# A change to a kernel

A Trainium2 kernel in Tile for eight cores. Each change is traced through the code before it is run; then its result is given, and at the end why.

## The inputs

From the reference program:

~~~python
kernel_name = 'mk_prb_d1_jaxref_r4_4adf6a'
~~~

The reference program's inputs, by name, type and shape, before any split over the cores:

~~~text
L0_attn_x: bfloat16 [1, 2048, 512]
L0_attn_x_q: bfloat16 [1, 1, 512]
L0_attn_x_k: bfloat16 [1, 1, 512]
L0_attn_x_v: bfloat16 [1, 1, 512]
L0_attn_Wq: bfloat16 [512, 512]
L0_attn_Wk: bfloat16 [512, 512]
L0_attn_Wv: bfloat16 [512, 512]
L0_attn_emb0: bfloat16 [1, 1, 512]
L0_attn_emb1: bfloat16 [1, 1, 512]
L0_ffn_Wr: bfloat16 [64, 512]
L0_ffn_router_bias: bfloat16 [64]
L0_ffn_affinity: bfloat16 [64, 4]
L0_ffn_te_W1: bfloat16 [256, 512]
L0_ffn_te_b1: bfloat16 [256]
L0_ffn_te_W2: bfloat16 [4, 256]
L0_ffn_te_b2: bfloat16 [4]
L0_ffn_Wg: bfloat16 [64, 512, 128]
L0_ffn_Wu: bfloat16 [64, 512, 128]
L0_ffn_Wd: bfloat16 [64, 128, 512]
L0_ffn_Sg: bfloat16 [2, 512, 512]
L0_ffn_Su: bfloat16 [2, 512, 512]
L0_ffn_Sd: bfloat16 [2, 512, 512]
~~~

## The kernel

This version passes the check below. Parts that the changes do not touch are left out, as marked.

~~~python
import numpy as np
import ml_dtypes
import concourse.bass as bass
from concourse import mybir
from concourse.kernels.custom_comms.mesh import (
    tile_mesh_allgather_device,
    tile_mesh_alltoall_device,
)
BF = mybir.dt.bfloat16
F32 = mybir.dt.float32
I32 = mybir.dt.int32
U32 = mybir.dt.uint32
ALU = mybir.AluOpType
ACTF = mybir.ActivationFunctionType
AX = mybir.AxisListType
ALL = [list(range(8))]
NT = 18
CAP = 288
NX = NT - 8
T = 2048
# ... lines 21 to 23 left out
def kernel(tc, ins, outs):
# ... lines 25 to 31 left out
    neg = np.where(p_[None, :] >= p_[:, None], 0.0, -30000.0)
    parts_b = [
        ("ident", np.eye(128)), ("ones", np.ones((128, 128))),
        ("ustr", (p_[:, None] < p_[None, :]).astype(np.float64)), ("neg", neg),
# ... lines 36 to 38 left out
    parts_f = [
        ("b1c", rows((e_ // 8) * 64 * 128 + (e_ % 8) * 128)), ("iotahi", rows((np.arange(8)[:, None] * 64 + np.arange(NT)[None, :]).reshape(-1))), ("dconst", rows((7 - e_ % 8) * 128)),
# ... lines 41 to 44 left out
    def build(parts, dt):
# ... lines 46 to 49 left out
        return off, np.concatenate([a for _, a in parts], 1).astype(dt)
# ... lines 51 to 54 left out
    before_d = nc.inline_tensor(np.repeat((np.arange(8)[None, :] < np.arange(8)[:, None]).astype(np.float64), 128, axis=1).astype(ml_dtypes.bfloat16), name="cst_before")
    own_d = nc.inline_tensor(np.concatenate([np.eye(8), np.eye(8, k=-1)], 1).astype(np.float32), name="cst_own")
    xn_own_d = nc.dram_tensor("xn_own_d", [256, 512], BF)
    ret_d = nc.dram_tensor("ret_d", [8 * CAP, 512], BF)
    xn_all_d = ret_d[0:T, :]
    rcv_d = nc.dram_tensor("rcv_d", [8 * CAP + 128, 512], BF)
    from contextlib import ExitStack
    with ExitStack() as st:
        cst = st.enter_context(tc.tile_pool(name="cst", bufs=1))
        wk = st.enter_context(tc.tile_pool(name="wk", bufs=2))
        ps = st.enter_context(tc.tile_pool(name="ps", bufs=1, space=bass.MemoryType.PSUM))
        def ps1(tag, shape, dt=F32):
            return ps.tile(list(shape), dt, tag=tag, bufs=2 if tag in "Sg" else 1, name="ps" + tag)
        def psS(shape=(128, 512), dt=F32):
            return ps1("S", shape, dt)
        turn = [0]
        def psR(shape=(128, 512), dt=F32):
            turn[0] += 1
            return ps1("Sg"[turn[0] % 2], shape, dt)
        ET = mybir.EngineType
        with tc.manual_schedule():
            def after(dma, ev):
                tc.add_manual_dep(getattr(dma, "ins", dma), getattr(ev, "ins", ev).name, mybir.DependencyInfo(mybir.DependencyClass.Sync, mybir.DependencyReason.DATA), reason="keep the DMA rings short")
            cbt = cst.tile(list(cb.shape), BF, name="cbt")
            cft = cst.tile(list(cf.shape), F32, name="cft")
            B = lambda n: cbt[:, offb[n][0]:offb[n][0] + offb[n][1]]
            C = lambda n: cft[:, offf[n][0]:offf[n][0] + offf[n][1]]
            xo = cst.tile([128, 2, 512], BF, name="xo")
# ... lines 83 to 95 left out
            nc.sync.dma_start(out=xo[:], in_=x[0].rearrange("(i p) d -> p i d", p=128))
            nc.scalar.dma_start(out=cbt[:], in_=cb_d[:, :])
            nc.sync.dma_start(out=Wr_n[:], in_=ins["L0_ffn_Wr"][:, :])
            nc.scalar.dma_start(out=te1_n[:], in_=ins["L0_ffn_te_W1"][:, :].rearrange("(o p) d -> p o d", p=128))
            nc.sync.dma_start(out=te2_n[:], in_=ins["L0_ffn_te_W2"][:, :])
            nc.scalar.dma_start(out=cft[:], in_=cf_d[:, :])
            for ci, c in enumerate("qkv"):
                nc.sync.dma_start(out=mix[:, ci, :], in_=ins["L0_attn_x_" + c][0, 0, :].rearrange("(k p) -> p k", p=128))
            nc.scalar.dma_start(out=b1[:], in_=ins["L0_ffn_te_b1"][:].rearrange("(o p) -> p o", p=128))
            nc.scalar.dma_start(out=b2[:], in_=ins["L0_ffn_te_b2"][:].partition_broadcast(128))
# ... lines 106 to 115 stand in the diff
            nc.gpsimd.memset(warm[:], 0.0)
            nc.scalar.activation(warm[:, 0:1], warm[:, 0:1], ACTF.Gelu)
            bs = cst.tile([128, 2, 6], F32, name="bs")
            mv = cst.tile([128, 2, 2], F32, name="mv")
            for i in range(2):
                nc.vector.bn_stats(bs[:, i, :], xo[:, i, :])
# ... lines 122 to 129 left out
            xn = cst.tile([128, 2, 512], BF, name="xn")
            for i in range(2):
                nc.vector.tensor_scalar(xn[:, i, :], xo[:, i, :], mv[:, i, 0:1], rs[:, i:i + 1], op0=ALU.subtract, op1=ALU.mult)
            xT = cst.tile([128, 4, 256], BF, name="xT")
            pt = ps1("t", [128, 4, 256], BF)
            for k in range(4):
                for i in range(2):
                    nc.tensor.transpose(pt[:, k, i * 128:(i + 1) * 128], xo[:, i, k * 128:(k + 1) * 128], identb)
            nc.scalar.copy(xT[:], pt[:])
            pw = ps1("o", [128, 4, 64], BF)
            for k in range(4):
                nc.tensor.transpose(pw[:, k, :], Wr_n[:, k * 128:(k + 1) * 128], identb[0:64, 0:64])
# ... lines 142 to 144 left out
            pt3 = psS((128, 4, 256), BF)
            for k in range(4):
                for o in range(2):
                    nc.tensor.transpose(pt3[:, k, o * 128:(o + 1) * 128], te1_n[:, o, k * 128:(k + 1) * 128], identb)
            nc.scalar.copy(te1T[:], pt3[:])
            pt4 = ps1("y", [128, 2, 4], BF)
            for o in range(2):
                nc.tensor.transpose(pt4[:, o, :], te2_n[:, o * 128:(o + 1) * 128], identb[0:4, 0:4])
            te2T = cst.tile([128, 2, 4], F32, name="te2T")
            nc.vector.tensor_copy(te2T[:], pt4[:])
            pm = ps1("y", [128, 8])
            for k in range(4):
                for i in range(2):
                    nc.tensor.matmul(pm[:, k:k + 1], xn[:, i, k * 128:(k + 1) * 128], B("ones")[:, 0:1], start=(i == 0), stop=(i == 1))
            for k in range(4):
                nc.tensor.matmul(pm[:, 4 + k:5 + k], xn[:, 1, k * 128:(k + 1) * 128], identb[:, 127:128], start=True, stop=True)
# ... lines 161 to 163 left out
            tile_mesh_allgather_device(tc, xma[:], xms[:], "R p k -> S p R k", replica_groups=ALL)
            nc.sync.dma_start(out=xn_own_d[:, :].rearrange("(i p) d -> p i d", p=128), in_=xn[:])
            after(load_wn("k"), ev_xms)
            nc.sync.dma_start(out=ownm[:], in_=own_d[bass.ds(pid, 1), :].partition_broadcast(128))
            nc.sync.dma_start(out=aff[:].rearrange("p e n -> p (e n)"), in_=ins["L0_ffn_affinity"][:, :].rearrange("e n -> (e n)").partition_broadcast(128))
            nc.sync.dma_start(out=bef[:], in_=before_d[bass.ds(pid, 1), :])
            emb = cst.tile([128, 2, 512], BF, name="emb")
            embh = cst.tile([128, 2, 64], BF, name="embh")
            for i in range(2):
                nc.sync.dma_start(out=emb[:, i, :], in_=ins[f"L0_attn_emb{i}"][0, 0, :].partition_broadcast(128))
                nc.sync.dma_start(out=embh[:, i, :], in_=ins[f"L0_attn_emb{i}"][0, 0, bass.ds(pid * 64, 64)].partition_broadcast(128))
            nc.sync.dma_start(out=rcv_d[8 * CAP:8 * CAP + 128, :], in_=zero[:])
            nc.sync.dma_start(out=ret_d[T:8 * CAP, :].rearrange("(n p) d -> p n d", p=128), in_=zero[:].unsqueeze(1).to_broadcast([128, 8 * CAP // 128 - 16, 512]))
            WgS = cst.tile([128, 2, 8, 4, 128], BF, name="WgS")
            WdS = cst.tile([128, 8, 512], BF, name="WdS")
# ... lines 179 to 181 left out
            def load_w(w, h):
                nmn = ("Wg", "Wu")[w]
                return nc.sync.dma_start(out=WgS[:, w, h * 4:h * 4 + 4].rearrange("p e k f -> p e (k f)"), in_=ins["L0_ffn_" + nmn][bass.ds(pid * 8 + h * 4, 4), :, :].rearrange("e (p k) f -> p e (k f)", k=4))
            def load_d(h):
                return nc.sync.dma_start(out=WdS[:, h * 4:h * 4 + 4], in_=ins["L0_ffn_Wd"][bass.ds(pid * 8 + h * 4, 4), :, :].rearrange("e f d -> f e d"))
            def load_s(tl, nmn, i):
                return nc.sync.dma_start(out=tl[:, i], in_=ins["L0_ffn_" + nmn][i].rearrange("(k p) d -> p k d", p=128))
            tile_mesh_allgather_device(tc, xn_all_d, xn_own_d[:, :], replica_groups=ALL)
            xnT = cst.tile([128, 4, 257], BF, name="xnT")
            pt2 = psR((128, 4, 256), BF)
            for k in range(4):
                for i in range(2):
                    nc.tensor.transpose(pt2[:, k, i * 128:(i + 1) * 128], xn[:, i, k * 128:(k + 1) * 128], identb)
            nc.scalar.copy(xnT[:, :, 1:257], pt2[:])
# ... lines 196 to 199 left out
            def mixin(ci):
                for k in range(4):
                    nc.scalar.activation(inT[:, ci, k, :], D[:, k, :], ACTF.Copy, scale=mixf[:, ci, k:k + 1])
            def mixadd(ci):
                nc.vector.tensor_add(inT[:, ci, :, :], inT[:, ci, :, :], xnT[:, :, 1:257])
            wT = {c: cst.tile([128, 4, 512], BF, name=f"wT{c}") for c in "qkv"}
            def wtrans(c):
                for h in range(2):
                    ptw = psR((128, 2, 512), BF)
                    for k in range(2):
                        for o in range(4):
                            nc.tensor.transpose(ptw[:, k, o * 128:(o + 1) * 128], wn[c][:, o, (2 * h + k) * 128:(2 * h + k + 1) * 128], identb)
                    nc.scalar.copy(wT[c][:, 2 * h:2 * h + 2, :], ptw[:])
            pr = ps1("o", [128, 3, 64])
            for k in range(4):
                nc.tensor.matmul(pr[:, 2, :], B("ones"), WrT[:, k, :], start=(k == 0), stop=(k == 3))
# ... lines 216 to 220 left out
            Lraw = cst.tile([128, 2, 64], F32, name="Lraw")
            nm = cst.tile([128, 2], F32, name="nm")
            nc.vector.tensor_scalar(nm[:], mv[:, :, 0], -1.0, None, op0=ALU.mult)
            for i in range(2):
                tmp = wk.tile([128, 64], F32, name="tmpl")
                nc.vector.scalar_tensor_tensor(tmp[:], cs[:], nm[:, i:i + 1], pr[:, i, :], op0=ALU.mult, op1=ALU.add)
                nc.vector.tensor_scalar(Lraw[:, i, :], tmp[:], rs[:, i:i + 1], None, op0=ALU.mult)
            LBr = cst.tile([128, 2, 64], F32, name="LBr")
            bc2 = lambda ap: ap.unsqueeze(1).to_broadcast([128, 2, 64])
            nc.vector.tensor_tensor(LBr[:], Lraw[:], bc2(rb[:]), op=ALU.add)
            wtrans("q")
            xmT = cst.tile([128, 4], F32, name="xmT")
            nc.vector.tensor_reduce(out=xmT[:], in_=xma[:, :, 0:4].rearrange("p r k -> p k r"), axis=AX.X, op=ALU.add)
# ... lines 234 to 238 left out
            with nc.allow_low_precision("one nonzero term"):
                nc.vector.tensor_reduce(out=xnT[:, :, 0], in_=prv[:], axis=AX.X, op=ALU.add)
            nc.vector.tensor_sub(D[:], xnT[:, :, 0:256], xnT[:, :, 1:257])
            ph = ps1("t", [128, 2])
# ... lines 243 to 247 left out
            for o in range(2):
                nc.scalar.activation(h1[:, o, :], ph[:, o:o + 1].to_broadcast([128, 128]), ACTF.Gelu, bias=b1[:, o:o + 1], scale=1.0 / T)
            pz = ps1("t", [128, 4])
            for o in range(2):
                nc.tensor.matmul(pz[:], h1[:, o, :], te2T[:, o, :], start=(o == 0), stop=(o == 1))
            nc.scalar.activation(warm[:, 1:2], warm[:, 1:2], ACTF.Exp)
# ... lines 254 to 256 left out
            nc.vector.tensor_reduce(out=zm[:, 0:1], in_=z[:], axis=AX.X, op=ALU.max, negate=True)
            nc.scalar.activation(z[:], z[:], ACTF.Exp, bias=zm[:, 0:1], accum_out=zm[:, 1:2])
# ... lines 259 to 261 left out
            nc.vector.reciprocal(zm[:, 2:3], zm[:, 1:2])
            nc.vector.tensor_scalar(z[:], z[:], zm[:, 2:3], 0.5, op0=ALU.mult, op1=ALU.mult)
            dom = cst.tile([128, 64], F32, name="dom")
            nc.vector.tensor_scalar(dom[:], aff[:, :, 0], z[:, 0:1], None, op0=ALU.mult)
            for n in range(1, 4):
                nc.vector.scalar_tensor_tensor(dom[:], aff[:, :, n], z[:, n:n + 1], dom[:], op0=ALU.mult, op1=ALU.add)
            mixadd(0)
# ... lines 269 to 283 stand in the diff
            rep = cst.tile([128, 2, 64], F32, name="rep")
            for i in range(2):
                nc.vector.max(v8[:, i, :], LB[:, i, :])
            nc.vector.memset(v8[:, :, 4:8], 3.0e38)
            for i in range(2):
                nc.vector.match_replace(out=rep[:, i, :], in_to_replace=v8[:, i, :], in_values=LB[:, i, :], imm_value=-3.0e38)
            M = cst.tile([128, 2, 64], BF, name="M")
            nc.vector.tensor_tensor(M[:], LB[:], rep[:], op=ALU.is_gt)
# ... lines 292 to 303 stand in the diff
            pb = ps1("t", [128, 2, 64])
            inc = cst.tile([128, 2, 64], BF, name="inc")
            Mf = M[:].rearrange("p i e -> p (i e)")
            incf = inc[:].rearrange("p i e -> p (i e)")
            nc.vector.tensor_tensor_scan(incf, B("rm64"), Mf, 0.0, op0=ALU.mult, op1=ALU.add)
            rk = cst.tile([128, 3, 64], F32, name="rk")
            nc.vector.tensor_copy(rk[:], pk[:])
            nc.vector.tensor_mul(incf, incf, Mf)
            for w in range(2):
                for r in range(8):
                    nc.tensor.matmul(pb[:, w, :], B("ones")[0:1, :] if w else bef[:, r * 128:(r + 1) * 128], cnt[:, r, :], start=(r == 0), stop=(r == 7))
            mixadd(1)
            qk(1, "k")
# ... lines 317 to 319 left out
            tile_mesh_alltoall_device(tc, A[:], qks[:], "R p S t -> S p R t", replica_groups=ALL)
            loc = cst.tile([128, 64], F32, name="loc")
            nc.vector.tensor_tensor_scan(loc[:], B("rm8"), rk[:, 0, :], 0.0, op0=ALU.mult, op1=ALU.add)
            nc.vector.tensor_sub(loc[:], loc[:], rk[:, 0, :])
            Qp = cst.tile([128, 2, 64], F32, name="Qp")
            nc.vector.tensor_tensor(Qp[:], rk[:, 1:3, :], bc2(loc[:]), op=ALU.add)
            nc.vector.tensor_scalar(Qp[:], Qp[:], 511.0, -256.0, op0=ALU.min, op1=ALU.add)
            def pick(dst, src):
                for i in range(2):
                    for j in range(4):
# ... lines 330 to 336 stand in the diff
            nc.vector.tensor_scalar(nti[:, 1, :], nti[:, 0, :], 7, None, op0=ALU.arith_shift_right)
            ntx = cst.tile([128, 64], F32, name="ntx")
            nc.vector.tensor_scalar(ntx[:], nti[:, 1, :], -1.0, 0.0, op0=ALU.add, op1=ALU.max)
            gr = cst.tile([128, 2, 64], F32, name="gr")
            nc.vector.tensor_tensor(gr[:], rk[:, 1:3, :], bc2(pb[:, 0, :]), op=ALU.add)
            Xi = cst.tile([128, 64], F32, name="Xi")
            nc.vector.tensor_tensor_scan(Xi[:], B("rm8"), ntx[:], 0.0, op0=ALU.mult, op1=ALU.add)
# ... lines 344 to 348 left out
            nc.vector.scalar_tensor_tensor(tt[:], gr[:], 128.0, bc2(dd[:]), op0=ALU.is_ge, op1=ALU.mult)
            nc.vector.tensor_tensor(gr[:], gr[:], bc2(C("b1c")), op=ALU.add)
# ... lines 351 to 353 left out
            pj = w8("pj")
            pick(pj, tt)
            pji = cst.tile([128, 5, 8], I32, name="pji")
# ... lines 357 to 361 left out
            hl = cst.tile([128, 4, 8], F32, name="hl")
            ev_hl = nc.vector.tensor_copy(hl[:], pji[:, 1:5, :])
            v1, ovq = w8("v1"), w8("ovq")
            v2 = hl[:, 3, :]
            nc.vector.tensor_scalar(ovq[:], hl[:, 2, :], CAP - 256.0, 1.0e6, op0=ALU.is_ge, op1=ALU.mult)
            nc.vector.tensor_scalar(v1[:], hl[:, 2, :], 0.0, -2.0, op0=ALU.is_ge, op1=ALU.mult)
            nc.vector.tensor_add(hl[:, 0, :], hl[:, 0, :], ovq[:])
            nc.vector.scalar_tensor_tensor(v1[:], v1[:], 1.0, C("tl1"), op0=ALU.add, op1=ALU.mult)
            hb = cst.tile([128, 4, 8], BF, name="hb")
# ... lines 371 to 376 stand in the diff
                for k in range(4):
                    nc.tensor.matmul(pv_[:], inT[:, 2, k, i * 128:(i + 1) * 128], wT["v"][:, k, :], start=(k == 0), stop=(k == 3))
                nc.scalar.activation(vs[:, i, :], pv_[:], ACTF.Tanh, scale=0.5)
            tile_mesh_alltoall_device(tc, va[:].rearrange("p (r i) f -> p r i f", i=2)[:, :, :, 0:64], vs[:], "R p i (S f) -> S p R i f", replica_groups=ALL)
            shg = cst.tile([128, 8, 256], BF, name="shg", tag="wTk")
            shu = cst.tile([128, 8, 2, 256], BF, name="shu")
            def shared_in(m):
                pg = psR((128, 2, 256))
                for w, tl in ((0, Sg), (1, Su)):
                    for k in range(4):
                        nc.tensor.matmul(pg[:, w, :], tl[:, m // 4, k, (m % 4) * 128:(m % 4 + 1) * 128], xnT[:, k, 1:257], start=(k == 0), stop=(k == 3))
                nc.scalar.activation(shg[:, m, :], pg[:, 0, :], ACTF.Tanh, scale=0.5)
                nc.scalar.copy(shu[:, m], pg[:])
            for m in range(4):
                shared_in(m)
# ... lines 392 to 396 left out
            hoh = cst.tile([128, 8, 8 * NT], BF, name="hoh", tag="bef")
            ptb = ps1("o", [128, 2, 8 * NT])
            b8 = lambda ap, n: ap.unsqueeze(2).to_broadcast([128, 8, n])
            nc.vector.tensor_tensor(oh0[:], B("iota128").unsqueeze(1).to_broadcast([128, 8, 128]), b8(hb[:, 1, :], 128), op=ALU.is_equal)
            nc.vector.tensor_tensor(oh[:, 0], oh0[:], b8(hb[:, 2, :], 128), op=ALU.mult)
            nc.vector.tensor_tensor(oh[:, 1], oh0[:], b8(hb[:, 3, :], 128), op=ALU.mult)
            for c in range(8):
                (nc.gpsimd if c in (1, 3, 5) else nc.vector).tensor_scalar(hoh[:, c, :], C("iotahi"), hl[:, 0, c:c + 1], None, op0=ALU.is_equal)
            for w in range(2):
                for c in range(8):
                    nc.tensor.matmul(ptb[:, w, :], oh[:, w, c, :], hoh[:, c, :], start=(c == 0), stop=(c == 7))
            tb = cst.tile([128, 8, 2, NT], BF, name="tb")
# ... lines 409 to 418 stand in the diff
            nc.vector.tensor_scalar(hold[:], Af, -TH, -0.5, op0=ALU.is_ge, op1=ALU.add)
            nc.vector.tensor_scalar(up[:], Af, TH, -0.5, op0=ALU.is_gt, op1=ALU.add)
            Xo = cst.tile([128, 8, 8], F32, name="Xo")
            nc.vector.tensor_tensor(Xo[:], Xi[:].rearrange("p (c e) -> p e c", c=8), ownm[:, 0:8].unsqueeze(1).to_broadcast([128, 8, 8]), op=ALU.mult)
            Xow = w8("Xow")
            nc.vector.tensor_reduce(out=Xow[:], in_=Xo[:], axis=AX.X, op=ALU.add)
# ... lines 425 to 427 left out
            nc.vector.tensor_reduce(out=tef[:], in_=tec[:], axis=AX.X, op=ALU.add)
            tei = cst.tile([128, NX], I32, name="tei")
            nc.vector.tensor_scalar(tei[:], tef[:], 7.0, None, op0=ALU.min)
            wn_ = lambda n, dt=F32: cst.tile([128, NT], dt, name=n)
            nz = cst.tile([128, 8, NT], F32, name="nz")
            ev_nz = nc.vector.scalar_tensor_tensor(nz[:], rt[:, :, 0, :], 0.0, C("src256").unsqueeze(2).to_broadcast([128, 8, NT]), op0=ALU.not_equal, op1=ALU.mult)
            so, s1, s2, ab = wn_("so"), wn_("s1"), wn_("s2"), wn_("ab")
            nc.vector.tensor_reduce(out=so[:], in_=nz[:].rearrange("p r n -> p n r"), axis=AX.X, op=ALU.add)
            nc.vector.tensor_reduce(out=s1[:], in_=rt[:, :, 0, :].rearrange("p r n -> p n r"), axis=AX.X, op=ALU.add)
            nc.vector.scalar_tensor_tensor(ab[:], s1[:], -1.0, s1[:], op0=ALU.mult, op1=ALU.max)
            nc.vector.tensor_scalar(ab[:], ab[:], -1.0, 0.0, op0=ALU.add, op1=ALU.max)
            gidx, sidx = wn_("gidx", I32), wn_("sidx", I32)
            ev_g = nc.vector.tensor_tensor(gidx[:], ab[:], so[:], op=ALU.add)
            nc.vector.tensor_reduce(out=s2[:], in_=rt[:, :, 1, :].rearrange("p r n -> p n r"), axis=AX.X, op=ALU.add)
            nc.vector.scalar_tensor_tensor(s2[:], so[:], CAP / 256.0, s2[:], op0=ALU.mult, op1=ALU.add)
# ... lines 443 to 450 left out
            for s in range(NT):
                xg = cst.tile([128, 512], BF, name=f"xg{s}")
                ev = nc.gpsimd.indirect_dma_start(out=xg[:], out_offset=None, in_=ret_d[:, :], in_offset=bass.IndirectOffsetOnAxis(ap=gidx[:, s:s + 1], axis=0))
                xgs.append(xg)
                if s == 1:
                    after(load_w(1, 1), ev)
                if s == 3:
                    after(load_d(1), ev)
                if s in (7, 9):
                    after(load_s((Sg, Su)[s == 9], ("Sg", "Su")[s == 9], 1), ev)
                if s in (13, 15):
# ... lines 462 to 511 stand in the diff
            nc.vector.tensor_scalar(hm[:, 1, :], pji[:, 1, :], 6, None, op0=ALU.arith_shift_right)
            nc.vector.tensor_scalar(ovf[:], hm[:, 0, :], float(NT), None, op0=ALU.is_ge)
            nc.vector.tensor_tensor(ovf[:], ovf[:], ovq[:], op=ALU.max)
            nc.vector.tensor_scalar(ovf[:], ovf[:], 1.0, None, op0=ALU.min)
# ... lines 516 to 530 stand in the diff
                nc.vector.memset(mx[:], -3.0e38)
                fbt = cst.tile([128, 1792], BF, name="fbt", tag="wnq")
                ml = cst.tile([128, 16, 65], BF, name="ml", tag="qks")
                fw = fbt[:, 0:1024].rearrange("p (w k f) -> p w k f", w=2, k=4)
                fd = fbt[:, 1024:1536]
                fh = fbt[:, 1536:1792]
                nc.vector.memset(ml[:], 0.0)
                for tt_ in range(16):
                    for c in range(tt_ // 4 + 1):
# ... lines 540 to 546 stand in the diff
                mx1 = cst.tile([128, 16], F32, name="mx1")
                nc.vector.tensor_reduce(out=mx1[:], in_=mx[:], axis=AX.X, op=ALU.max)
                nc.vector.tensor_scalar(ml[:, :, 64], mx1[:], -1.0, None, op0=ALU.mult)
                for tt_ in range(16):
# ... lines 551 to 556 stand in the diff
                fo = cst.tile([128, 2, 64], F32, name="fo")
                nc.vector.tensor_tensor(fL[:], Lraw[:], bc2(dom[:]), op=ALU.add)
                nc.vector.tensor_reduce(out=fn[:, :, 0], in_=fL[:], axis=AX.X, op=ALU.max, negate=True)
                for i in range(2):
                    nc.scalar.activation(fE[:, i, :], fL[:, i, :], ACTF.Exp, bias=fn[:, i, 0:1], accum_out=fn[:, i, 1:2])
                    nc.vector.scalar_tensor_tensor(fE[:, i, :], fE[:, i, :], 1.0, M[:, i, :], op0=ALU.mult, op1=ALU.mult, accum_out=fn[:, i, 2:3])
                nc.vector.scalar_tensor_tensor(fn[:, :, 3], fn[:, :, 1], 1e-8, fn[:, :, 2], op0=ALU.mult, op1=ALU.add)
                nc.vector.reciprocal(fn[:, :, 3], fn[:, :, 3])
                nc.vector.memset(fo[:], 0.0)
                for i in range(2):
                    for j in range(4):
                        c = i * 4 + j
                        nc.vector.scalar_tensor_tensor(fL[:, i, :], inc[:, i, :], float(j + 1), ovf[:, c:c + 1].to_broadcast([128, 64]), op0=ALU.is_equal, op1=ALU.mult)
# ... lines 570 to 572 left out
                with tc.For_i(0, 64) as fe:
                    for w, nmn in ((0, "Wg"), (1, "Wu")):
                        nc.sync.dma_start(out=fw[:, w], in_=ins["L0_ffn_" + nmn][bass.ds(fe, 1), :, :].rearrange("e (k p) f -> p (e k) f", p=128))
                    nc.sync.dma_start(out=fd, in_=ins["L0_ffn_Wd"][bass.ds(fe, 1), :, :].rearrange("e f d -> f (e d)"))
                    pS = psS((128, 2, 256))
                    for w in range(2):
                        for k in range(4):
                            nc.tensor.matmul(pS[:, w, :], fw[:, w, k, :], xnT[:, k, 1:257], start=(k == 0), stop=(k == 3))
                    nc.scalar.activation(ft[:], pS[:, 0, :], ACTF.Tanh, scale=0.5)
                    nc.vector.scalar_tensor_tensor(ft[:], ft[:], 1.0, pS[:, 0, :], op0=ALU.add, op1=ALU.mult)
                    nc.vector.scalar_tensor_tensor(fh, ft[:], 0.5, pS[:, 1, :], op0=ALU.mult, op1=ALU.mult)
                    for i in range(2):
# ... lines 585 to 682 stand in the diff
~~~

## The check

Each version is built for the chip and then run in the instruction-level simulator with its race detector on. The run must end, and the outputs must be finite and agree with the reference within bounds. A version can fail by a data race, a semaphore race, a deadlock, NaN or inf, wrong values, a read of memory that it has not written, or a refusal by the build. The simulator fills memory that was never written with NaN and refuses most reads of bytes that still belong to an earlier tile. Tile gives a tile its slot at its first write; tiles of one tag take their slots in the order in which the code first writes them, while other ready work may be reordered; a deadlock over slots is found when the kernel is built. The race detector takes semaphore waits and drains, with what follows from them, as order. Queue order serves between TensorE's matmuls and transposes, except in the row-tile case below; on another engine it does not order a compute instruction's write after an earlier compute instruction's read, whatever the distance. It also counts as data races, when nothing orders them, two engines on one PSUM bank and 32-partition quadrant, reads included; two matmuls from different row tiles of one tiling mode into one bank and quadrant; and two Pool instructions in which different Q7 cores both read or both write the same 16 partitions, the cores being counted from each operand's start partition. A wait on an engine's compute instruction covers its earlier compute instructions. Most reads of SBUF or PSUM bytes last written under another tensor's name are refused, padding included.

## Change 1, to the kernel above

~~~diff
--- before.py
+++ after.py
@@ -106,10 +106,12 @@
             nc.scalar.dma_start(out=rb[:], in_=ins["L0_ffn_router_bias"][:].partition_broadcast(128))
             load_wn("q")
             kbt = cst.tile([65, T], BF, name="kbt")
+            qb = cst.tile([65, T], BF, name="qb")
             va = cst.tile([128, 16, 65], BF, name="va")
             zero = cst.tile([128, 512], BF, name="zero")
             nc.gpsimd.memset(zero[:], 0.0)
             nc.gpsimd.memset(kbt[64:65, :], 1.0)
+            nc.gpsimd.memset(qb[64:65, :], 0.0)
             nc.gpsimd.memset(va[:, :, 64:65], 1.0)
             identb = B("ident")
             warm = cst.tile([1, 2], F32, name="warm")
@@ -269,15 +271,15 @@
             after(load_wn("v"), ev_z)
             qks = cst.tile([128, 8, 256], BF, name="qks")
             qks4 = qks[:].rearrange("p (m two) t -> p two m t", two=2)
-            def qk(ci, c):
-                for h in range(2):
+            def qk(ci, c, hs=None):
+                for h in (range(2) if hs is None else hs):
                     pq = psR((128, 2, 256))
                     for m in range(2):
                         for k in range(4):
                             nc.tensor.matmul(pq[:, m, :], wT[c][:, k, (2 * h + m) * 128:(2 * h + m + 1) * 128], inT[:, ci, k, :], start=(k == 0), stop=(k == 3))
                     for two in range(2):
                         nc.scalar.copy(qks4[ci * 64:(ci + 1) * 64, two, 2 * h:2 * h + 2], pq[two * 64:(two + 1) * 64])
-            qk(0, "q")
+            qk(0, "q", (0,))
             LB = cst.tile([128, 2, 64], F32, name="LB")
             nc.vector.tensor_tensor(LB[:], LBr[:], bc2(dom[:]), op=ALU.add)
             v8 = cst.tile([128, 2, 8], F32, name="v8")
@@ -292,12 +294,17 @@
             pk = ps1("y", [128, 3, 64])
             for i in range(2):
                 nc.tensor.matmul(pk[:, 0, :], B("ones"), M[:, i, :], start=(i == 0), stop=(i == 1))
+            qk(0, "q", (1,))
             cown = cst.tile([1, 64], BF, name="cown")
             nc.vector.tensor_copy(cown[:], pk[0:1, 0, :])
             embm = cst.tile([128, 512], F32, name="embm")
             base = cst.tile([128, 2, 512], F32, name="base")
             cnt = cst.tile([1, 8, 64], BF, name="cnt")
             tile_mesh_allgather_device(tc, cnt[:], cown[:], "R p e -> S p R e", replica_groups=ALL)
+            nc.gpsimd.tensor_tensor(embm[:], emb[:, 0, :], emb[:, 1, :], op=ALU.add)
+            nc.gpsimd.tensor_scalar(embm[:], embm[:], 0.5, None, op0=ALU.mult)
+            for i in range(2):
+                nc.gpsimd.tensor_tensor(base[:, i, :], embm[:], xo[:, i, :], op=ALU.add)
             nc.tensor.matmul(pk[:, 1, :], B("ustr"), M[:, 0, :], start=True, stop=True)
             nc.tensor.matmul(pk[:, 2, :], B("ones"), M[:, 0, :], start=True, stop=False)
             nc.tensor.matmul(pk[:, 2, :], B("ustr"), M[:, 1, :], start=False, stop=True)
@@ -330,7 +337,6 @@
                         junk = wk.tile([128, 64], F32, name="junk", bufs=4)
                         nc.vector.scalar_tensor_tensor(junk[:], inc[:, i, :], float(j + 1), src[:, i, :], op0=ALU.is_equal, op1=ALU.mult, accum_out=dst[:, i * 4 + j:i * 4 + j + 1])
             w8 = lambda n, dt=F32: cst.tile([128, 8], dt, name=n)
-            mixadd(2)
             nti = cst.tile([128, 2, 64], I32, name="nti")
             ev_cnt = nc.vector.tensor_scalar(nti[:, 0, :], pb[:, 1, :], 127.0, None, op0=ALU.add)
             after(load_s(Sg, "Sg", 0), ev_cnt)
@@ -371,6 +377,7 @@
             nc.vector.tensor_copy(hb[:, 1, :], hl[:, 1, :])
             nc.vector.tensor_copy(hb[:, 2, :], v1[:])
             nc.vector.tensor_copy(hb[:, 3, :], v2)
+            mixadd(2)
             vs = cst.tile([128, 2, 512], BF, name="vs", tag="xT")
             for i in range(2):
                 pv_ = psR()
@@ -409,10 +416,6 @@
             nc.vector.tensor_copy(tb[:].rearrange("p s w n -> p w s n"), ptb[:].rearrange("p w (s n) -> p w s n", s=8))
             rt = cst.tile([128, 8, 2, NT], BF, name="rt")
             tile_mesh_alltoall_device(tc, rt[:].rearrange("p r v n -> p r (v n)"), tb[:].rearrange("p s v n -> p s (v n)"), "R p S f -> S p R f", replica_groups=ALL)
-            nc.gpsimd.tensor_tensor(embm[:], emb[:, 0, :], emb[:, 1, :], op=ALU.add)
-            nc.gpsimd.tensor_scalar(embm[:], embm[:], 0.5, None, op0=ALU.mult)
-            for i in range(2):
-                nc.gpsimd.tensor_tensor(base[:, i, :], embm[:], xo[:, i, :], op=ALU.add)
             Af = A[:].rearrange("p r t -> p (r t)")
             hold = cst.tile([128, T], BF, name="hold", tag="wnq")
             up = cst.tile([128, T], BF, name="up", tag="wnk")
@@ -462,50 +465,139 @@
                     after(load_s(Sd, "Sd", s == 15), ev)
             bits = cst.tile([128, T], BF, name="bits", tag="inT")
             nc.vector.tensor_tensor_scan(bits[:], up[:], hold[:], -0.5, op0=ALU.max, op1=ALU.min)
-            def ffn(s0):
+            fst = {}
+            def fT(s0, eng):
                 pair = (s0, s0 + 1)
-                wgv, wdv = {}, {}
-                for s in pair:
-                    if s < 8:
-                        wgv[s] = lambda w, k, s=s: WgS[:, w, s, k, :]
-                        wdv[s] = WdS[:, s, :]
-                    else:
-                        ev = nc.tensor.value_load(tei[0:1, s - 8:s - 7], min_val=0, max_val=7)
-                        wgv[s] = lambda w, k, ev=ev: WgS[:, w, bass.ds(ev, 1), k, :].rearrange("p a f -> p (a f)")
-                        wdv[s] = WdS[:, bass.ds(ev, 1), :].rearrange("p a d -> p (a d)")
                 ptx = ps1("t", [128, 2, 4, 128], BF)
                 for b, s in enumerate(pair):
                     xgk = xgs[s][:].rearrange("s (p k) -> s k p", k=4)
                     for k in range(4):
                         nc.tensor.transpose(ptx[:, b, k, :], xgk[:, k, :], identb)
                 xgT = wk.tile([128, 2, 4, 128], BF, name="xgT", bufs=2)
-                (nc.scalar.copy if s0 == 0 else nc.vector.tensor_copy)(xgT[:, 0], ptx[:, 0])
+                eng(xgT[:, 0], ptx[:, 0])
                 nc.scalar.copy(xgT[:, 1], ptx[:, 1])
+                fst[s0] = xgT
+            def fG(s0):
+                pair = (s0, s0 + 1)
+                xgT = fst[s0]
                 pg = ps1("g", [128, 2, 2, 128])
+                wdv = {}
                 for b, s in enumerate(pair):
+                    if s < 8:
+                        wgv = lambda w, k: WgS[:, w, s, k, :]
+                        wdv[s] = WdS[:, s, :]
+                    else:
+                        ev = nc.tensor.value_load(tei[0:1, s - 8:s - 7], min_val=0, max_val=7)
+                        wgv = lambda w, k: WgS[:, w, bass.ds(ev, 1), k, :].rearrange("p a f -> p (a f)")
+                        wdv[s] = WdS[:, bass.ds(ev, 1), :].rearrange("p a d -> p (a d)")
                     for w in range(2):
                         for k in range(4):
-                            nc.tensor.matmul(pg[:, w, b, :], wgv[s](w, k), xgT[:, b, k, :], start=(k == 0), stop=(k == 3))
+                            nc.tensor.matmul(pg[:, w, b, :], wgv(w, k), xgT[:, b, k, :], start=(k == 0), stop=(k == 3))
                 th = wk.tile([128, 2, 128], F32, name="the", bufs=3)
                 nc.scalar.activation(th[:], pg[:, 0], ACTF.Tanh, scale=0.5)
+                fst[s0] = (pg, th, wdv)
+            def fH(s0):
+                pg, th, wdv = fst[s0]
                 nc.vector.scalar_tensor_tensor(th[:], th[:], 1.0, pg[:, 0], op0=ALU.add, op1=ALU.mult)
                 hT = wk.tile([128, 2, 128], BF, name="hT", bufs=3)
                 nc.vector.tensor_tensor(hT[:], th[:], pg[:, 1], op=ALU.mult)
+                fst[s0] = (hT, wdv)
+            def fY(s0, eng):
+                pair = (s0, s0 + 1)
+                hT, wdv = fst[s0]
                 py = ps1("y", [128, 2, 512])
                 ye = wk.tile([128, 2, 512], BF, name="ye", bufs=3)
                 for b, s in enumerate(pair):
                     nc.tensor.matmul(py[:, b, :], hT[:, b, :], wdv[s], start=True, stop=True)
-                    (nc.scalar.copy if b else nc.vector.tensor_copy)(ye[:, b, :], py[:, b, :])
-                for b, s in enumerate(pair):
+                    (nc.scalar.copy if b else eng)(ye[:, b, :], py[:, b, :])
+                fst[s0] = ye
+            def fS(s0):
+                ye = fst[s0]
+                for b, s in enumerate((s0, s0 + 1)):
                     ins_ = nc.gpsimd.indirect_dma_start(out=ret_d[:, :], out_offset=bass.IndirectOffsetOnAxis(ap=sidx[:, s:s + 1], axis=0), in_=ye[:, b, :], in_offset=None, bounds_check=8 * CAP - 1, oob_is_err=False)
                     ins_ = getattr(ins_, "ins", ins_)
                     if s:
                         tc.declare_no_dep(ins_, group="ret", reason="the slots of different tiles return to different rows")
                     tc.add_to_no_dep_group("ret", ins_)
-            qb = bits[0:65]
+            qt = qb[:].rearrange("p (g b i q) -> p g b i q", g=2, b=4, i=2)
+            atts = [cst.tile([128, 8, 64], BF, name=f"att{i}") for i in range(2)]
+            def score(i, g, jt):
+                b0 = max(0, -((8 * g + i - jt) // 2))
+                w = 512 - b0 * 128
+                diag = 8 * g + 2 * b0 + i == jt
+                pS = psS()
+                nc.tensor.matmul(pS[:, 0:w], kbt[:, jt * 128:(jt + 1) * 128], qt[:, g, b0:4, i, :], start=True, stop=not diag)
+                if diag:
+                    nc.tensor.matmul(pS[:, 0:128], identb, B("neg"), start=False, stop=True)
+                Pt = wk.tile([128, 512], BF, name="Pt", bufs=4)
+                nc.scalar.activation(Pt[:, 0:w], pS[:, 0:w], ACTF.Exp, scale=4.0)
+                return Pt, b0 * 128, w
+            def value(i, g, jt, po, sc):
+                Pt, lo, w = sc
+                nc.tensor.matmul(po[:, lo:512], va[:, jt, :], Pt[:, 0:w], start=(jt == 0), stop=(jt == 8 * g + 6 + i))
+            def norm_a(po):
+                oT = wk.tile([65, 512], BF, name="oT")
+                nc.vector.tensor_copy(oT[:], po[:])
+                return oT
+            def norm_b(i, g, oT):
+                pot = psS((128, 4, 66), BF)
+                for b in range(4):
+                    nc.tensor.transpose(pot[:, b, 0:65], oT[:, b * 128:(b + 1) * 128], identb[0:65, 0:65])
+                rd = wk.tile([128, 4], F32, name="rd")
+                nc.vector.reciprocal(rd[:], pot[:, :, 64])
+                nc.vector.tensor_scalar(rd[:], rd[:], 0.5, None, op0=ALU.mult)
+                for b in range(4):
+                    nc.vector.scalar_tensor_tensor(atts[i][:, g * 4 + b, :], pot[:, b, 0:64], rd[:, b:b + 1], dE[:], op0=ALU.mult, op1=ALU.mult)
+            def attention():
+                pend, tail = [], []
+                for i in range(2):
+                    for g in range(2):
+                        po = ps1("o", [65, 512])
+                        for jt in range(8 * g + 7 + i):
+                            pend.append((i, g, jt, po, score(i, g, jt)))
+                            if len(pend) > 2:
+                                v = pend.pop(0)
+                                value(*v)
+                                if tail and v[2] >= 1:
+                                    norm_b(*tail.pop())
+                                if v[2] == 8 * v[1] + 6 + v[0]:
+                                    tail.append((v[0], v[1], norm_a(v[3])))
+                            yield
+                    if i == 1:
+                        break
+                while pend:
+                    v = pend.pop(0)
+                    value(*v)
+                if tail:
+                    norm_b(*tail.pop())
+                norm_b(1, 1, norm_a(po))
+                yield
+            units = attention()
+            def att_(n):
+                for _ in range(n):
+                    next(units, None)
             nc.vector.tensor_copy(kbt[0:64, :], bits[64:128, :])
-            kb = kbt[:]
-            ffn(0)
+            nc.vector.tensor_copy(qb[0:64, :], bits[0:64, :])
+            V_ = nc.vector.tensor_copy
+            A_ = nc.scalar.copy
+            fT(0, A_)
+            fG(0)
+            fT(2, A_)
+            fH(0)
+            fG(2)
+            fY(0, A_)
+            fS(0)
+            dE = cst.tile([128, 64], F32, name="dE")
+            nc.vector.tensor_tensor(dE[:], embh[:, 1, :], embh[:, 0, :], op=ALU.subtract)
+            fH(2)
+            att_(2)
+            fT(4, V_)
+            att_(1)
+            fG(4)
+            fY(2, V_)
+            fS(2)
+            fH(4)
+            att_(2)
             hm = cst.tile([128, 2, 8], I32, name="hm")
             ovf = w8("ovf")
             nc.vector.tensor_scalar(hm[:, 0, :], pji[:, 1, :], 63, None, op0=ALU.bitwise_and)
@@ -516,15 +608,84 @@
             am = cst.tile([128, 3], F32, name="am")
             nc.vector.tensor_reduce(out=am[:, 0:1], in_=ovf[:], axis=AX.X, op=ALU.max)
             nc.vector.tensor_reduce(out=am[:, 1:2], in_=bits[:], axis=AX.X, op=ALU.max, apply_absolute_value=True)
-            nc.vector.tensor_scalar(bits[64:65, :], bits[64:65, :], 0.0, None, op0=ALU.mult)
             nc.vector.tensor_scalar(am[:, 1:2], am[:, 1:2], 0.5, 1.0, op0=ALU.is_le, op1=ALU.subtract)
             bad = cst.tile([128, 1], BF, name="bad")
             nc.vector.tensor_tensor(bad[:], am[:, 0:1], am[:, 1:2], op=ALU.subtract)
-            pbad = ps1("o", [1, 1])
+            pbad = ps1("t", [1, 1])
             nc.tensor.matmul(pbad[:], bad[:], B("ones")[:, 0:1], start=True, stop=True)
             badi = cst.tile([1, 1], I32, name="badi")
             nc.vector.tensor_scalar(badi[:], pbad[:], 0.0, None, op0=ALU.is_gt)
-            ffn(2)
+            fT(6, V_)
+            att_(1)
+            fG(6)
+            fY(4, V_)
+            fS(4)
+            fH(6)
+            att_(2)
+            fT(8, V_)
+            att_(1)
+            fG(8)
+            fY(6, V_)
+            fS(6)
+            fH(8)
+            att_(2)
+            L = cst.tile([128, 2, 64], F32, name="L")
+            nc.vector.tensor_tensor(L[:], Lraw[:], bc2(dom[:]), op=ALU.add)
+            nmx = cst.tile([128, 2, 4], F32, name="nmx")
+            nc.vector.tensor_reduce(out=nmx[:, :, 0], in_=L[:], axis=AX.X, op=ALU.max, negate=True)
+            E = cst.tile([128, 2, 64], F32, name="E")
+            sE = cst.tile([128, 2, 64], F32, name="sE")
+            wj = w8("wj")
+            for i in range(2):
+                nc.scalar.activation(E[:, i, :], L[:, i, :], ACTF.Exp, bias=nmx[:, i, 0:1], accum_out=nmx[:, i, 1:2])
+                nc.vector.scalar_tensor_tensor(sE[:, i, :], E[:, i, :], 1.0, M[:, i, :], op0=ALU.mult, op1=ALU.mult, accum_out=nmx[:, i, 2:3])
+            pick(wj, sE)
+            nc.vector.scalar_tensor_tensor(nmx[:, :, 3], nmx[:, :, 1], 1e-8, nmx[:, :, 2], op0=ALU.mult, op1=ALU.add)
+            nc.vector.reciprocal(nmx[:, :, 3], nmx[:, :, 3])
+            nc.vector.tensor_scalar(nmx[:, :, 3], nmx[:, :, 3], 0.5, None, op0=ALU.mult)
+            nov, rrow = w8("nov"), w8("rrow")
+            nc.vector.scalar_tensor_tensor(rrow[:], hm[:, 1, :], float(CAP), hl[:, 2, :], op0=ALU.mult, op1=ALU.add)
+            nc.vector.tensor_scalar(rrow[:], rrow[:], 256.0, None, op0=ALU.add)
+            nc.vector.tensor_scalar(nov[:], ovf[:], -1.0, 1.0, op0=ALU.mult, op1=ALU.add)
+            for i in range(2):
+                nc.vector.scalar_tensor_tensor(wj[:, i * 4:i * 4 + 4], wj[:, i * 4:i * 4 + 4], nmx[:, i, 3:4], nov[:, i * 4:i * 4 + 4], op0=ALU.mult, op1=ALU.mult)
+            rri = w8("rri", I32)
+            nc.vector.scalar_tensor_tensor(rrow[:], ovf[:], 16384.0, rrow[:], op0=ALU.mult, op1=ALU.add)
+            nc.vector.tensor_scalar(rri[:], rrow[:], 8.0 * CAP, None, op0=ALU.min)
+            fT(10, V_)
+            att_(1)
+            fG(10)
+            fY(8, V_)
+            fS(8)
+            fH(10)
+            att_(2)
+            dg = cst.tile([128, 8, 128], BF, name="dg", tag="xn")
+            for c in range(8):
+                nc.vector.tensor_scalar(dg[:, c, :], identb, wj[:, c:c + 1], None, op0=ALU.mult)
+            fT(12, V_)
+            att_(1)
+            fG(12)
+            fY(10, V_)
+            fS(10)
+            fH(12)
+            att_(2)
+            fT(14, V_)
+            att_(1)
+            fG(14)
+            fY(12, V_)
+            fS(12)
+            fH(14)
+            att_(2)
+            fT(16, V_)
+            att_(1)
+            fG(16)
+            fY(14, V_)
+            fS(14)
+            fH(16)
+            att_(2)
+            fY(16, V_)
+            fS(16)
+            att_(5)
             bv = nc.values_load(badi[0:1, 0:1], engines=[ET.PE, ET.Activation, ET.DVE, ET.SP, ET.Pool], min_val=0, max_val=1)
             with tc.If(bv > 0):
                 mx = cst.tile([128, 16, 4], F32, name="mx")
@@ -540,7 +701,7 @@
                         w = min(512, (tt_ + 1) * 128 - c * 512)
                         diag = c == tt_ // 4
                         pS = psS()
-                        nc.tensor.matmul(pS[:, 0:w], qb[0:64, tt_ * 128:(tt_ + 1) * 128], kb[0:64, c * 512:c * 512 + w], start=True, stop=not diag)
+                        nc.tensor.matmul(pS[:, 0:w], qb[0:64, tt_ * 128:(tt_ + 1) * 128], kbt[0:64, c * 512:c * 512 + w], start=True, stop=not diag)
                         if diag:
                             nc.tensor.matmul(pS[:, w - 128:w], B("neg"), identb, start=False, stop=True)
                         nc.vector.tensor_reduce(out=mx[:, tt_, c:c + 1], in_=pS[:, 0:w], axis=AX.X, op=ALU.max)
@@ -551,6 +712,11 @@
                     pS = psS()
                     nc.tensor.matmul(pS[0:65, 0:128], ml[:, tt_, :], identb, start=True, stop=True)
                     nc.vector.tensor_copy(qb[64:65, tt_ * 128:(tt_ + 1) * 128], pS[64:65, 0:128])
+                for g in range(2):
+                    po = ps1("o", [65, 512])
+                    for jt in range(8 * g + 7):
+                        value(0, g, jt, po, score(0, g, jt))
+                    norm_b(0, g, norm_a(po))
                 fL = cst.tile([128, 2, 64], F32, name="fL")
                 fE = cst.tile([128, 2, 64], F32, name="fE")
                 fn = cst.tile([128, 2, 4], F32, name="fn")
@@ -585,98 +751,47 @@
                         pS = psS()
                         nc.tensor.matmul(pS[:], fh[:, i * 128:(i + 1) * 128], fd, start=True, stop=True)
                         nc.vector.scalar_tensor_tensor(base[:, i, :], pS[:], fE[:, i, bass.ds(fe, 1)], base[:, i, :], op0=ALU.mult, op1=ALU.add)
-        tc.no_sync_barrier()
-        with tc.manual_schedule(engines={ET.Pool, ET.SP}):
-            for s in range(4, NT, 2):
-                ffn(s)
-            qt = qb.rearrange("p (g b i q) -> p g b i q", g=2, b=4, i=2)
-            dE = cst.tile([128, 64], F32, name="dE")
-            nc.vector.tensor_tensor(dE[:], embh[:, 1, :], embh[:, 0, :], op=ALU.subtract)
-            atrs = []
-            def attention(i):
-                att = cst.tile([128, 8, 64], BF, name=f"att{i}")
-                for g in range(2):
-                    po = ps1("o", [65, 512])
-                    njt = 8 * g + 7 + i
-                    for jt in range(njt):
-                        b0 = max(0, -((8 * g + i - jt) // 2))
-                        lo = b0 * 128
-                        w = 512 - lo
-                        diag = 8 * g + 2 * b0 + i == jt
-                        pS = psS()
-                        nc.tensor.matmul(pS[:, 0:w], kb[:, jt * 128:(jt + 1) * 128], qt[:, g, b0:4, i, :], start=True, stop=not diag)
-                        if diag:
-                            nc.tensor.matmul(pS[:, 0:128], identb, B("neg"), start=False, stop=True)
-                        Pt = wk.tile([128, 512], BF, name="Pt", bufs=4)
-                        nc.scalar.activation(Pt[:, 0:w], pS[:, 0:w], ACTF.Exp, scale=4.0)
-                        nc.tensor.matmul(po[:, lo:512], va[:, jt, :], Pt[:, 0:w], start=(jt == 0), stop=(jt == njt - 1))
-                    oT = wk.tile([65, 512], BF, name="oT")
-                    nc.vector.tensor_copy(oT[:], po[:])
-                    pot = ps1("o", [128, 4, 66], BF)
-                    for b in range(4):
-                        nc.tensor.transpose(pot[:, b, 0:65], oT[:, b * 128:(b + 1) * 128], identb[0:65, 0:65])
-                    rd = wk.tile([128, 4], F32, name="rd")
-                    nc.vector.reciprocal(rd[:], pot[:, :, 64])
-                    nc.vector.tensor_scalar(rd[:], rd[:], 0.5, None, op0=ALU.mult)
-                    for b in range(4):
-                        nc.vector.scalar_tensor_tensor(att[:, g * 4 + b, :], pot[:, b, 0:64], rd[:, b:b + 1], dE[:], op0=ALU.mult, op1=ALU.mult)
-                return att
-            for m in range(4, 8):
-                shared_in(m)
-            att0 = attention(0)
-            L = cst.tile([128, 2, 64], F32, name="L")
-            nc.vector.tensor_tensor(L[:], Lraw[:], bc2(dom[:]), op=ALU.add)
-            nmx = cst.tile([128, 2, 4], F32, name="nmx")
-            nc.vector.tensor_reduce(out=nmx[:, :, 0], in_=L[:], axis=AX.X, op=ALU.max, negate=True)
-            E = cst.tile([128, 2, 64], F32, name="E")
-            sE = cst.tile([128, 2, 64], F32, name="sE")
-            wj = w8("wj")
-            for i in range(2):
-                nc.scalar.activation(E[:, i, :], L[:, i, :], ACTF.Exp, bias=nmx[:, i, 0:1], accum_out=nmx[:, i, 1:2])
-                nc.vector.scalar_tensor_tensor(sE[:, i, :], E[:, i, :], 1.0, M[:, i, :], op0=ALU.mult, op1=ALU.mult, accum_out=nmx[:, i, 2:3])
-            pick(wj, sE)
-            nc.vector.scalar_tensor_tensor(nmx[:, :, 3], nmx[:, :, 1], 1e-8, nmx[:, :, 2], op0=ALU.mult, op1=ALU.add)
-            nc.vector.reciprocal(nmx[:, :, 3], nmx[:, :, 3])
-            nc.vector.tensor_scalar(nmx[:, :, 3], nmx[:, :, 3], 0.5, None, op0=ALU.mult)
-            nov, rrow = w8("nov"), w8("rrow")
-            nc.vector.scalar_tensor_tensor(rrow[:], hm[:, 1, :], float(CAP), hl[:, 2, :], op0=ALU.mult, op1=ALU.add)
-            nc.vector.tensor_scalar(rrow[:], rrow[:], 256.0, None, op0=ALU.add)
-            nc.vector.tensor_scalar(nov[:], ovf[:], -1.0, 1.0, op0=ALU.mult, op1=ALU.add)
-            for i in range(2):
-                nc.vector.scalar_tensor_tensor(wj[:, i * 4:i * 4 + 4], wj[:, i * 4:i * 4 + 4], nmx[:, i, 3:4], nov[:, i * 4:i * 4 + 4], op0=ALU.mult, op1=ALU.mult)
-            rri = w8("rri", I32)
-            nc.vector.scalar_tensor_tensor(rrow[:], ovf[:], 16384.0, rrow[:], op0=ALU.mult, op1=ALU.add)
-            nc.vector.tensor_scalar(rri[:], rrow[:], 8.0 * CAP, None, op0=ALU.min)
-            dg = cst.tile([128, 8, 128], BF, name="dg", tag="xn")
-            for c in range(8):
-                nc.vector.tensor_scalar(dg[:, c, :], identb, wj[:, c:c + 1], None, op0=ALU.mult)
             tile_mesh_alltoall_device(tc, rcv_d[0:8 * CAP, :], ret_d[:, :], "R (S q) d -> S (R q) d", sizes={"q": CAP}, replica_groups=ALL)
             rgs = []
             for c in range(8):
                 rg = cst.tile([128, 512], BF, name=f"rg{c}", tag=f"xg{c}")
                 nc.gpsimd.indirect_dma_start(out=rg[:], out_offset=None, in_=rcv_d[:, :], in_offset=bass.IndirectOffsetOnAxis(ap=rri[:, c:c + 1], axis=0))
                 rgs.append(rg)
+            atr = [cst.tile([128, 8, 64], BF, name=f"atr{i}") for i in range(2)]
+            def a2a(i):
+                tile_mesh_alltoall_device(tc, atr[i][:], atts[i][:], "R p S f -> S p R f", replica_groups=ALL)
+            for m in range(4, 8):
+                shared_in(m)
+                att_(3)
             hsT = cst.tile([128, 8, 256], BF, name="hsT", tag="wTq")
             for m in range(0, 8, 2):
                 nc.vector.scalar_tensor_tensor(hsT[:, m:m + 2, :], shg[:, m:m + 2, :], 1.0, shu[:, m:m + 2, 0, :], op0=ALU.add, op1=ALU.mult)
                 nc.vector.tensor_tensor(hsT[:, m:m + 2, :], hsT[:, m:m + 2, :], shu[:, m:m + 2, 1, :], op=ALU.mult)
             ga = cst.tile([128, 2, 8, 512], BF, name="ga", tag="big0")
-            def finish(i, att):
+            def shared_out(i):
                 py = ps1("t", [128, 512])
                 for m in range(8):
                     nc.tensor.matmul(py[:], hsT[:, m, i * 128:(i + 1) * 128], Sd[:, m // 4, m % 4, :], start=(m == 0), stop=(m == 7))
                 nc.vector.scalar_tensor_tensor(base[:, i, :], py[:], 0.5, base[:, i, :], op0=ALU.mult, op1=ALU.add)
+            def combine(i):
                 pf = ps1("y", [128, 512])
                 for j in range(4):
                     c = i * 4 + j
                     nc.tensor.matmul(pf[:], dg[:, c, :], rgs[c][:], start=(j == 0), stop=(j == 3))
                 nc.vector.tensor_add(base[:, i, :], base[:, i, :], pf[:])
-                atr = cst.tile([128, 8, 64], BF, name=f"atr{i}")
-                tile_mesh_alltoall_device(tc, atr[:], att[:], "R p S f -> S p R f", replica_groups=ALL)
+            def final(i):
                 fin = cst.tile([128, 512], BF, name=f"fin{i}")
-                nc.vector.tensor_add(fin[:], base[:, i, :], atr[:].rearrange("p r f -> p (r f)"))
+                nc.vector.tensor_add(fin[:], base[:, i, :], atr[i][:].rearrange("p r f -> p (r f)"))
                 tile_mesh_allgather_device(tc, ga[:, i], fin[:], "R p d -> S p R d", replica_groups=ALL)
                 nc.sync.dma_start(out=out[0].rearrange("(r i p) d -> p i r d", p=128, i=2)[:, i], in_=ga[:, i])
-            finish(0, att0)
-            att1 = attention(1)
-            finish(1, att1)
+            a2a(0)
+            att_(3)
+            shared_out(0)
+            att_(3)
+            combine(0)
+            final(0)
+            shared_out(1)
+            combine(1)
+            att_(100)
+            a2a(1)
+            final(1)
~~~

### Trace

Step 1, the hunks in order.
- Hunk 1: new SBUF tile `qb` [65, 2048] BF (4096 bytes per partition). Pool sets row 64 to 0.
- Hunk 2: `qk` takes `hs`; only h=0 of q runs here.
- Hunk 3: h=1 of q runs after the `pk[:, 0, :]` matmuls. The `embm`/`base` Pool work moves up behind the `cnt` allgather.
- Hunks 4 and 5: `mixadd(2)` moves down to just before `vs`.
- Hunk 6: the old place of the `embm`/`base` work is emptied.
- Hunk 7: `ffn` is split into fT/fG/fH/fY/fS (PSUM tags t, g, y). Attention becomes a generator (tags S, o; SBUF `Pt`, `oT`, `rd`). First pairs are interleaved with it.
- Hunk 8: `pbad` moves from tag o to tag t; the in-place scaling of `bits[64:65]` goes; the remaining pairs, routing weights and `att_` calls now stand before the `If`.
- Hunks 9 and 10: the fallback reads `kbt` and `qb`, and gains a loop with `po = ps1("o", [65, 512])`.
- Hunk 11: `no_sync_barrier` and the second schedule block go; the tail runs in the same manual schedule.

Step 2, `qb`. Is every row written before `score` reads it? `nc.gpsimd.memset(qb[64:65, :], 0.0)` writes row 64 and `nc.vector.tensor_copy(qb[0:64, :], bits[0:64, :])` writes rows 0 to 63, both ahead of the first `att_`. The name is `qb` throughout, so all 65 rows are covered. The SBUF total cannot be formed from the printed lines.

Step 3, the split of `qk`. Both halves come before `tile_mesh_alltoall_device(tc, A[:], qks[:], ...)`, and `inT[:, 0]` is complete after `mixadd(0)`. Each `pq` is emptied by its two copies at once. Nothing is held over.

Step 4, Pool work moved up. `embm` reads `emb`, filled by DMAs written earlier; `base` reads `xo`. Both are distinct tiles, and the semaphores come from Tile. `mixadd(2)` still precedes the `vs` matmuls that read `inT[:, 2]`, and `bits` (tag inT) is written afterwards.

Step 5, PSUM banks. S has 2 buffers of one bank, g has 2, t has 1, o has 1, and y has one buffer of [128,2,512] F32, which is two banks. The sum is 8. `pot` is now a psS tile of 4*66*2 = 528 bytes and fits one bank.

Step 6, the pair pipeline. Can a slot be asked for before its release is written?
- xgT has 2 buffers: fT(0), fG(0), fT(2), then fG(2) before fT(4).
- g has 2 buffers: pg(0) is finished by fH(0) before fG(2), and pg(2) by fH(2) before fG(4).
- t: each ptx is copied out inside fT, and `pbad` is read by `badi` before fT(6).
- y: both halves of py are copied inside fY.

None of these holds a slot against a later request.

Step 7, the generator's count. Trips per (i, g) are `8 * g + 7 + i`: (0,0) 7, (0,1) 15, (1,0) 8, (1,1) 16. The units are 1–7, 8–22, 23–30 and 31–46. With `if len(pend) > 2`, unit n issues score n and then value n−2.
- Unit 3 issues value 1, the first write of po(0,0).
- Unit 9 issues value 7, the last one, then `norm_a`.
- Unit 10 issues value 8, the first write of po(0,1), after the copy that frees tag o.
- Unit 24 issues value 22 and `norm_a` for (0,1).
- Unit 25 issues value 23, the first write of po(1,0).
- Unit 26 issues value 24 (jt=1) and `norm_b` for (0,1).
- po(1,0) ends with value 30 at unit 32.

Inside the generator tag o changes hands cleanly.

Step 8, units issued before the `If`. After fH(2): 2. Around fG(4): 1+2, total 5. The groups for pairs 6, 8, 10, 12, 14 and 16 add 3 each: 8, 11, 14, 17, 20, 23. `att_(5)` after `fS(16)` gives 28. Values 1 to 26 are issued, so po(1,0) has been written by values 23 to 26 (jt 0 to 3). Still outstanding are values 27 to 30 and its `norm_a`.

Step 9, the fallback's request. Inside `with tc.If(bv > 0):` stands `po = ps1("o", [65, 512])`, first written by `value(0, 0, 0, po, ...)`. Is tag o free? Its `bufs` is 1, because `ps1` gives two buffers only to tags in "Sg". The only slot belongs to po(1,0). Its last accesses are value 30 and the `norm_a` copy at unit 32. The first `att_` after the `If` is `att_(3)` in the loop `for m in range(4, 8): shared_in(m)`, which issues units 29 to 31; unit 32 comes on the next trip. All of these are written after the block, and TensorE value matmuls 27 to 30 stand behind it.

Could the order be rearranged? The whole stretch is inside `with tc.manual_schedule():`, so the written order is kept. Tiles of one tag are also first written in code order. The first fallback write needs the slot of po(1,0), whose release needs instructions that follow the block. That is a cycle. Whether `bv` is 0 at run time does not help: the slot is assigned when the kernel is built, with the block's instructions in it.

Step 10, other fallback effects. The block also rewrites `qb[64:65]` after units 23 to 28 have already scored with row 64 at 0, so (1,0) would mix two scales if the branch were taken. That matters only when `bv` is 1. `Pt` has 4 buffers with 2 pending, and each fallback value follows its score, so from a free pool it needs no more.

Step 11, the tail. `a2a(0)` comes at unit 40, after `norm_b` for (0,1) at unit 26. `att_(100)` drains the rest: the final flush issues values 45 and 46 and then `norm_b(1, 1, ...)` before `a2a(1)`. `rg` reuses xg tags after their transposes. `dg` reuses xn after its last reads in the printed lines.

Step 12, weighing. The data paths traced hold up. The one-slot tag o is held by a half-accumulated po(1,0) across an `If` that asks for the same tag, on every schedule that keeps the written order. The forecast is a slot deadlock found when the kernel is built, ahead of any wrong value in the fallback.

Verdict before the run: it deadlocks (chance of passing: 6 in 100).

### Result

The version deadlocked.

~~~text
concourse.bass_interp.DeadlockException: Deadlock detected!
Tile Pt_1765 (needed by I-1568, BassTileConditionalBlock from kernel.py::690) is waiting for a slot of tag 'Pt' (without tag= or offset=, a tile's tag is its name) of pool 'wk' (bufs=4); only 2 of that tag's slots are held (by Pt_1545, Pt_1551), but this control-flow block can't start until as many are free as its body uses.
If the tiles on a line above must be live at the same time, raise bufs= for their tag or give some of them another tag.
Core 0, ins I-1975, InstRemoteDMABroadcastHostgenTriggerAnt from custom_comms/mesh.py::135 deadlocked waiting for instruction I-1568, BassTileConditionalBlock from kernel.py::690 to start in instruction I-1975
Core 0, ins I-1976, InstRegisterAlu from custom_comms/mesh.py::135 deadlocked waiting for instruction I-1975, InstRemoteDMABroadcastHostgenTriggerAnt from custom_comms/mesh.py::135 to start in instruction I-1976
Core 0, ins I-1978, InstRemoteDMABroadcastHostgenTriggerAnt from custom_comms/mesh.py::144 deadlocked waiting for instruction I-1975, InstRemoteDMABroadcastHostgenTriggerAnt from custom_comms/mesh.py::135 to complete in instruction I-1978
Core 0, ins I-1978, InstRemoteDMABroadcastHostgenTriggerAnt from custom_comms/mesh.py::144 deadlocked waiting for instruction I-1976, InstRegisterAlu from custom_comms/mesh.py::135 to start in instruction I-1978
Core 0, ins I-1979, InstRemoteWaitInc from custom_comms/mesh.py::156 deadlocked waiting for instruction I-1975, InstRemoteDMABroadcastHostgenTriggerAnt from custom_comms/mesh.py::135 to complete in instruction I-1979
Core 0, ins I-1979, InstRemoteWaitInc from custom_comms/mesh.py::156 deadlocked waiting for instruction I-1978, InstRemoteDMABroadcastHostgenTriggerAnt from custom_comms/mesh.py::144 to complete in instruction I-1979
Core 0, ins I-1982, InstRegisterMove from kernel.py::758 deadlocked waiting for instruction I-1979, InstRemoteWaitInc from custom_comms/mesh.py::156 to start in instruction I-1982
[cut]
~~~

## Trying a fix

The conditional block (I-1568) needs its body's count of `Pt` slots free before it starts; of 4, `Pt_1545` and `Pt_1551` are held. The `att_` calls before the `If` total 23, then `att_(5)` makes 28. Unit n issues score n and value n-2, so scores 27 and 28 keep their `Pt`; values 27 and 28 stand behind the block in manual order. `po` of (1,0) also holds the one `o` slot. `att_(5)` before the `If` set this off, with a flush only after i=1. A repair must leave no half-finished pair and keep all of i=1 behind the rewrite of `qb[64:65]`. More `bufs` would not do that. Flushing after each i makes i=0 exactly 22+1=23 units, so `att_(5)` goes. The other lines are printed cut.

~~~diff
--- before.py
+++ after.py
@@ -564,13 +564,11 @@
                                     tail.append((v[0], v[1], norm_a(v[3])))
                             yield
-                    if i == 1:
-                        break
-                while pend:
-                    v = pend.pop(0)
-                    value(*v)
-                if tail:
-                    norm_b(*tail.pop())
-                norm_b(1, 1, norm_a(po))
-                yield
+                    while pend:
+                        v = pend.pop(0)
+                        value(*v)
+                    if tail:
+                        norm_b(*tail.pop())
+                    norm_b(i, 1, norm_a(po))
+                    yield
             units = attention()
             def att_(n):
@@ -686,5 +684,4 @@
             fY(16, V_)
             fS(16)
-            att_(5)
             bv = nc.values_load(badi[0:1, 0:1], engines=[ET.PE, ET.Activation, ET.DVE, ET.SP, ET.Pool], min_val=0, max_val=1)
             with tc.If(bv > 0):
~~~

At unit 23 values 21 and 22, `norm_a` and `norm_b` of (0,1) are written, so tags `Pt`, `S`, `o`, `oT` and `rd` have all their releases ahead of the block. The fallback then rewrites `atts[0]`, and i=1 reads one consistent `qb`. After the block `att_(100)` still drains all 25 units before `a2a(1)`. The risks are a space total that the printed lines do not give, and a fault of the single manual schedule in the tail that the deadlock hid. Chance of passing: 82 in 100.

The patched version passed the check.

The patched version passed. It was not run on a chip. This confirms that finishing i=0 before the block cures the slot deadlock, and that no hidden fault fails the check. It moves scores 23 to 28 behind the block, of which only score 23 was written among the pairs, and relies on exactly 23 units. `att_(5)` did not set the deadlock off by itself: without it, but with the old flush, the 23 units still leave scores 22 and 23 pending at the block. "`att_(100)` still drains all 25 units" is false: `att_(3)` runs six times first, 18 units, so 7 remain. Either hunk alone is untested.

## Why change 1 failed

The rule is in the message: a control-flow block cannot start while tiles that its body does not itself use leave it fewer slots of a tag than its body uses. So in this manual schedule, which keeps the written order, a slot whose last reader is written behind the block can never be given back in time. Before the change the block stood ahead of `tc.no_sync_barrier()`, and all of `attention(0)` and `attention(1)` behind it, each value matmul written right after its score, so no attention tile was live at the block.

On a chip. The build stops while the instructions are being ordered, so no program exists and nothing reaches a chip.

The trace in hindsight. The forecast was right, but the tag the message reports is `Pt`, not the `o` that steps 9 and 12 blame. Step 8 decided it: its count is correct, and it leaves two scores pending.

Step 10 clears `Pt` wrongly: "so from a free pool it needs no more". The pool was not free. The step counted the two pending tiles but tested them against the body's own order, never against the block's start.

The `o` cycle stands in the code, though no printed line of the message confirms it; the patched version removes both. Step 10's mix of two scales for (1,0) is a second reason not to start i=1 early: in the patched version all its scores are written after the block and read one `qb`.

To carry over. When a change suspends a software pipeline across a `tc.If`, list for every tag the body uses, SBUF tags included, the tiles still live there whose last reader is written after it. By the message's rule a live tile that the body does not itself use does harm only where it leaves the body fewer slots of that tag than it uses.
